# A change to a kernel

A Trainium2 kernel in raw Bass. Each change is traced through the code before it is run; then its result is given, and at the end why.

## The inputs

From the reference program:

~~~python
kernel_name = 'mk_xattn_ffn_d1_seqx_r8_eb4c59'
~~~

The reference program's inputs, by name, type and shape:

~~~text
x: float32 [8, 128, 512]
ctx_4096: float32 [8, 128, 512]
mask_BxSxS2_bk0: bool [8, 128, 128]
L0_xattn_position_bias: float32 [32, 128, 128]
L0_xattn_ln_weight: float32 [512]
L0_xattn_w_q: float32 [4096, 512]
L0_xattn_w_k: float32 [4096, 512]
L0_xattn_w_v: float32 [4096, 512]
L0_xattn_w_out: float32 [512, 4096]
L0_ffn_w_codes: int32 [512, 512]
L0_ffn_absmax: float32 [512, 8]
L0_ffn_W_a: float32 [512, 16]
L0_ffn_W_b: float32 [16, 512]
~~~

## The kernel

This version passes the check below. Parts that the changes do not touch are left out, as marked.

~~~python
from contextlib import ExitStack
import numpy as np
import concourse.bass as bass
from concourse import mybir
P = 128
B = 8
L = 128
D = 512
C = D // P
H = 32
DH = 128
G = 4
GROUPS = H // G
T = B * L
HT = T // 2
HB = B // 2
R = 16
LORA_SCALE = 32.0 / 16.0
EPS = 1e-5
MASKED = -3e38
QK = 2 * C * DH
OB = D + L
SLICE = C * D // GROUPS
# ... lines 24 to 26 left out
       0.7229568362236023, 1.0)
PROJ_FIRST = B + C + 4
PROJ_GROUP = 4 * G + B
PROJ_BANKS = 2
OUT_FIRST = 2 * C
OUT_HEAD = 2 + B
OUT_BANKS = 4
f32 = mybir.dt.float32
f32r = mybir.dt.float32r
bf16 = mybir.dt.bfloat16
i32 = mybir.dt.int32
u8 = mybir.dt.uint8
ALU = mybir.AluOpType
ACT = mybir.ActivationFunctionType
AX = mybir.AxisListType
def halves(h):
    return range(h * HB, (h + 1) * HB)
def xattn_ffn(nc, x_d, ctx_d, mask_d, lnw_d, qk_d, ob_d, wv_d, codes_d, absmax_d, wa_d, wb_d, out_d):
    with ExitStack() as ctx:
        def sb(name, shape, dt=f32):
            return ctx.enter_context(nc.sbuf_tensor(name, shape, dt))
        def sem(name):
            return ctx.enter_context(nc.semaphore(name))
        xn_hi = sb("xn_hi", [P, C, T], f32r)
        xn_lo = sb("xn_lo", [P, C, T], f32r)
        ctx_hi = sb("ctx_hi", [P, C, T], f32r)
        ctx_lo = sb("ctx_lo", [P, C, T], f32r)
        resid = sb("resid", [P, B, D])
        v = sb("v", [P, B, G * DH])
        qT = sb("qT", [P, T])
        kT = sb("kT", [P, T])
        qk_raw = sb("qk_raw", [P, 2, QK])
        qk_hi = sb("qk_hi", [P, 2, QK], f32r)
        qk_lo = sb("qk_lo", [P, 2, QK], f32r)
# ... lines 61 to 63 left out
        wv_raw = sb("wv_raw", [P, C, G * DH])
        wv_hi = sb("wv_hi", [P, C, G * DH], f32r)
        wv_lo = sb("wv_lo", [P, C, G * DH], f32r)
        bias = sb("bias", [P, 2, B, L])
        mask_add = sb("mask_add", [P, B, L], bf16)
# ... lines 69 to 72 left out
        w_ffn = sb("w_ffn", [P, C * D])
# ... lines 74 to 78 left out
        lnw = sb("lnw", [P, C])
# ... lines 80 to 83 left out
        row_valid = sb("row_valid", [P, B])
        stats = sb("stats", [P, B, 6])
        mean_var = sb("mean_var", [P, B, 2])
# ... lines 87 to 89 left out
        both = sb("both", [P, B])
        minus_half = sb("minus_half", [P, B])
        ctx_raw = v[:, :, :].rearrange("p b n -> p (b n)").rearrange("p (h c t) -> p h c t", h=2, c=C)
        mask_words = qk_raw[:, 1, 0:B * L // 4].bitcast(i32)
        mask_raw = mask_words.bitcast(u8).rearrange("p (b k) -> p b k", b=B)
        wa = bias[0:R, 1, 0:4, :].rearrange("p b k -> p (b k)")
        wb = bias[0:R, 1, 4:8, :].rearrange("p b k -> p (b k)")
        def stage(b):
            t = (p, pT)[b % 4 // 2]
            return t[:, (b % 2) * 4:(b % 2) * 4 + 4, :].rearrange("p b k -> p (b k)")
        def hidden(b):
            return bias[:, 0, (b % 2) * 4:(b % 2) * 4 + 4, :].rearrange("p b k -> p (b k)")
        proj_ps = [ctx.enter_context(nc.psum_tensor(f"proj_ps{i}", [P, D], f32)) for i in range(PROJ_BANKS)]
        out_ps = [ctx.enter_context(nc.psum_tensor(f"out_ps{i}", [P, D], f32)) for i in range(OUT_BANKS)]
        s_ps = [ctx.enter_context(nc.psum_tensor(f"s_ps{i}", [P, HB, L], f32)) for i in range(2)]
        ctx_loaded = [sem(f"ctx_loaded{i}") for i in range(2)]
        x_loaded = [sem(f"x_loaded{i}") for i in range(2)]
        mask_loaded = sem("mask_loaded")
        small_loaded = sem("small_loaded")
        qk_loaded = [sem(f"qk_loaded{i}") for i in range(2)]
        ob_loaded = [sem(f"ob_loaded{i}") for i in range(2)]
        wv_loaded = sem("wv_loaded")
        codes_loaded = sem("codes_loaded")
        stored = sem("stored")
        ctx_hi_done = sem("ctx_hi_done")
        ctx_lo_done = sem("ctx_lo_done")
        qk_hi_done = sem("qk_hi_done")
        qk_lo_done = sem("qk_lo_done")
        wo_hi_done = sem("wo_hi_done")
        wo_lo_done = sem("wo_lo_done")
        wv_hi_done = sem("wv_hi_done")
        wv_lo_done = sem("wv_lo_done")
        mask_done = sem("mask_done")
        bias_done = sem("bias_done")
        const_done = sem("const_done")
        proj_done = sem("proj_done")
        proj_drained = sem("proj_drained")
        out_done = sem("out_done")
        out_drained = sem("out_drained")
        scores_done = sem("scores_done")
# ... lines 130 to 135 left out
        p_read = sem("p_read")
        pT_done = sem("pT_done")
        attn_hi_done = sem("attn_hi_done")
        stats_done = sem("stats_done")
        norm_step = sem("norm_step")
        norm_done = sem("norm_done")
        staged = sem("staged")
# ... lines 143 to 150 left out
        def _(sp):
            def load_qk(h, slot):
                sp.dma_start(qk_raw[:, slot, :], qk_d[h]).then_inc(qk_loaded[slot], 16)
            def load_ob(h, slot):
                sp.dma_start(ob_raw[:, slot, :], ob_d[h]).then_inc(ob_loaded[slot], 16)
            def load_wv(g):
                sp.dma_start(wv_raw[:, :, :].rearrange("p c n -> p (c n)"), wv_d[g]).then_inc(wv_loaded, 16)
            def load_codes(g):
                sp.dma_start(codes[:, :], codes_d[g]).then_inc(codes_loaded, 16)
                for s in range(2):
                    sp.dma_start(absmax[64 * s:64 * s + 64, :],
                                 absmax_d[g, s].partition_broadcast(64)).then_inc(codes_loaded, 16)
            sp.dma_start(ctx_raw[:, 0, :, :], ctx_d[0]).then_inc(ctx_loaded[0], 16)
            load_wv(0)
            for hf in range(2):
                sp.dma_start(resid[:, hf * HB:(hf + 1) * HB, :],
                             x_d[hf * HB:(hf + 1) * HB].rearrange("b t d -> t b d")).then_inc(x_loaded[hf], 16)
                if hf == 0:
                    sp.dma_start(ctx_raw[:, 1, :, :], ctx_d[1]).then_inc(ctx_loaded[1], 16)
                    sp.dma_start(mask_words, mask_d).then_inc(mask_loaded, 16)
            sp.dma_start(lnw[:, :], lnw_d).then_inc(small_loaded, 16)
            sp.dma_start(wa, wa_d).then_inc(small_loaded, 16)
            sp.dma_start(wb, wb_d).then_inc(small_loaded, 16)
            load_qk(0, 0)
            load_ob(0, 0)
            load_ob(1, 1)
            load_codes(0)
# ... lines 178 to 185 left out
            def group(g, last):
                if not last:
                    sp.wait_ge(wv_lo_done, C * (g + 1))
                    load_wv(g + 1)
                for j in range(G):
                    h = G * g + j
                    if not (last and j + 4 >= G):
                        sp.wait_ge(qk_lo_done, h + 3)
                        load_qk(h + 4, j % 2)
                    if not (last and j + 3 >= G):
                        sp.wait_ge(wo_lo_done, h + 2)
                        sp.wait_ge(bias_done, h + 2)
                        load_ob(h + 3, (j + 1) % 2)
                if not last:
                    sp.wait_ge(decoded, g + 1)
                    load_codes(g + 1)
            with sp.Fori(0, GROUPS - 1) as g:
                group(g, False)
            group(GROUPS - 1, True)
            for b in range(B):
                sp.wait_ge(out_drained, OUT_BANKS + OUT_FIRST + OUT_HEAD * H + ffn_chain(b, 1) + 1)
                sp.dma_start(out_d[b], resid[:, b, :]).then_inc(stored, 16)
            sp.wait_ge(stored, 16 * B)
        @block.gpsimd
        def _(pool):
# ... lines 211 to 215 left out
            pool.wait_ge(ident_step, 1)
            pool.affine_select(out=ident[:, :], in_=ident[:, :], compare_op=ALU.not_equal, fill=1.0, base=0,
                               pattern=[[-1, P]], channel_multiplier=1).then_inc(const_done, 1)
            steps = [0]
            def norm(ins):
                ins.then_inc(norm_step, 1)
                steps[0] += 1
                pool.wait_ge(norm_step, steps[0])
# ... lines 224 to 268 left out
            def group(g, last):
                for j in range(G):
                    h = G * g + j
                    passed(p_done, 2 * h + 2)
                    if not (last and j == G - 1):
                        passed(ob_loaded[(j + 1) % 2], 16 * (2 * g + (j + 1) // 2 + 1))
                        make_bias((j + 1) % 2)
                    decode(g, j)
            with pool.Fori(0, GROUPS - 1) as g:
                group(g, False)
            group(GROUPS - 1, True)
            base = 2 * B
            for b in range(B):
                one = slice(b, b + 1)
                pool.wait_ge(stats_done, base + 2 * (b + 1))
                norm(pool.tensor_scalar(rms_a[:, one], mean_var[:, b, 1:2], EPS, None, ALU.add))
                pool.tensor_tensor(rstd[:, one], rms_a[:, one], minus_half[:, one], ALU.pow).then_inc(norm_done, 1)
        @block.scalar
        def _(act):
            def copy(out, in_, **kw):
                return act.activation(out, in_, ACT.Copy, **kw)
            def split_wv(c, source):
                copy(wv_hi[:, c, :], source).then_inc(wv_hi_done, 1)
            act.wait_ge(ctx_loaded[0], 16)
            for c in range(C):
                copy(ctx_hi[:, c, 0:HT], ctx_raw[:, 0, c, :]).then_inc(ctx_hi_done, 1)
            act.wait_ge(wv_loaded, 16)
            for c in range(C):
                split_wv(c, wv_raw[:, c, :])
            act.wait_ge(ctx_loaded[1], 16)
            for c in range(C):
                copy(ctx_hi[:, c, HT:T], ctx_raw[:, 1, c, :]).then_inc(ctx_hi_done, 1)
            def drain(n, bank, out, **kw):
                act.wait_ge(proj_done, n + 1)
                copy(out, proj_ps[bank][:, :], **kw).then_inc(proj_drained, 1)
            for b in range(HB):
                drain(b, b % 2, v[:, b, :])
            act.wait_ge(qk_loaded[0], 16)
            copy(qk_hi[:, 0, :], qk_raw[:, 0, :]).then_inc(qk_hi_done, 1)
            for b in range(HB, B):
                drain(b, b % 2, v[:, b, :])
            for c in range(C):
                drain(B + c, c % 2, w_ffn[:, c * D:(c + 1) * D], scale=LORA_SCALE)
            for hf in range(2):
                drain(B + C + hf, hf, kT[:, hf * HT:(hf + 1) * HT])
            act.wait_ge(qk_loaded[1], 16)
            copy(qk_hi[:, 1, :], qk_raw[:, 1, :]).then_inc(qk_hi_done, 1)
            act.wait_ge(small_loaded, 48)
            for hf in range(2):
# ... lines 318 to 327 left out
            def group(g, last):
                for j in range(G):
                    h = G * g + j
                    final = last and j == G - 1
                    n = PROJ_FIRST + PROJ_GROUP * g + 4 * j
                    for hf in range(2):
                        act.wait_ge(max_done, 2 * h + hf + 1)
                        for b in halves(hf):
                            e = act.activation(p[:, b, :], p[:, b, :], ACT.Exp, bias=neg_max[:, b:b + 1],
                                               accum_out=prob_sum[:, b:b + 1])
                        e.then_inc(exp_done, 1)
                    if not final:
                        for hf in range(2):
                            drain(n + hf, hf, qT[:, hf * HT:(hf + 1) * HT])
                        slot = (j + 1) % 2
                        act.wait_ge(ob_loaded[slot], 16 * (2 * g + (j + 1) // 2 + 1))
                        act.wait_ge(out_done, OUT_FIRST + OUT_HEAD * h)
                        copy(wo_hi[:, slot, :], ob_raw[:, slot, 0:D]).then_inc(wo_hi_done, 1)
                        drain(n + 2, 0, kT[:, 0:HT])
                    for hf in range(2):
                        act.wait_ge(out_done, OUT_FIRST + OUT_HEAD * h + hf + 1)
                        copy(attn_hi[:, hf * HT:(hf + 1) * HT],
                             out_ps[(2 * j + hf) % OUT_BANKS][:, :]).then_inc(attn_hi_done, 1)
                    if not final:
                        drain(n + 3, 1, kT[:, HT:T])
                    if not (last and j + 3 >= G):
                        slot = (j + 1) % 2
                        act.wait_ge(qk_loaded[slot], 16 * (2 * g + (j + 3) // 2 + 1))
                        copy(qk_hi[:, slot, :], qk_raw[:, slot, :]).then_inc(qk_hi_done, 1)
                    if not last:
                        if j == 0:
                            act.wait_ge(wv_loaded, 16 * (g + 2))
                        for c in ((0, 1), (2,), (3,), ())[j]:
                            split_wv(c, wv_raw[:, c, :])
                    else:
                        act.wait_ge(decoded, GROUPS if j == G - 1 else GROUPS - 1)
                        split_wv(j, w_ffn[:, j * D:(j + 1) * D])
                    if not last and j == G - 1:
                        for b in range(B):
                            drain(n + 4 + b, b % 2, v[:, b, :])
            with act.Fori(0, GROUPS - 1) as g:
                group(g, False)
            group(GROUPS - 1, True)
            for b in range(B):
                act.wait_ge(out_done, OUT_FIRST + OUT_HEAD * H + ffn_chain(b, 0) + 1)
                copy(xn_hi[:, :, b * L:(b + 1) * L],
                     out_ps[ffn_chain(b, 0) % OUT_BANKS][:, :].rearrange("p (c t) -> p c t", c=C)).then_inc(attn_hi_done, 1)
        @block.vector
        def _(dve):
            def lo(out, whole, hi):
                return dve.tensor_tensor(out, whole, hi.bitcast(f32), ALU.subtract)
            def out_count(h):
                return OUT_FIRST + OUT_HEAD * h
            dve.memset(neg_max[:, :], 0.0).then_inc(out_drained, OUT_BANKS)
            dve.memset(row_scale[:, :], 0.0).then_inc(p_read, 2)
            dve.memset(recip[:, :], 0.0).then_inc(pT_done, 2)
            dve.wait_ge(ctx_loaded[0], 16)
            for c in range(C):
                dve.wait_ge(ctx_hi_done, c + 1)
                lo(ctx_lo[:, c, 0:HT], ctx_raw[:, 0, c, :], ctx_hi[:, c, 0:HT]).then_inc(ctx_lo_done, 1)
            for c in range(C):
                dve.wait_ge(wv_hi_done, c + 1)
                lo(wv_lo[:, c, :], wv_raw[:, c, :], wv_hi[:, c, :]).then_inc(wv_lo_done, 1)
            def tile_stats(b, before):
                dve.bn_stats(stats[:, b, :], resid[:, b, :]).then_inc(stats_done, 1)
                dve.wait_ge(stats_done, before + 1)
                dve.bn_aggr(mean_var[:, b, :], stats[:, b, :]).then_inc(stats_done, 1)
            dve.wait_ge(x_loaded[0], 16)
            for b in halves(0):
                tile_stats(b, 2 * b)
            for c in range(C):
                dve.wait_ge(ctx_hi_done, C + c + 1)
                lo(ctx_lo[:, c, HT:T], ctx_raw[:, 1, c, :], ctx_hi[:, c, HT:T]).then_inc(ctx_lo_done, 1)
            dve.wait_ge(x_loaded[1], 16)
            for b in halves(1):
                tile_stats(b, 2 * b)
            dve.wait_ge(qk_hi_done, 1)
            lo(qk_lo[:, 0, :], qk_raw[:, 0, :], qk_hi[:, 0, :]).then_inc(qk_lo_done, 1)
            dve.wait_ge(mask_loaded, 16)
            dve.tensor_scalar(mask_add[:, :, :], mask_raw, 1.0, -MASKED, ALU.subtract, ALU.mult).then_inc(mask_done, 1)
            dve.tensor_reduce(row_valid[:, :], mask_raw, AX.X, ALU.max).then_inc(mask_done, 1)
            for b in range(B):
                if b % HB == 0:
                    dve.wait_ge(norm_done, b // HB + 1)
                if b == HB:
                    dve.wait_ge(out_done, C)
                dve.tensor_scalar(stage(b), resid[:, b, :], mean_var[:, b, 0:1], both[:, b:b + 1],
                                  ALU.subtract, ALU.mult).then_inc(staged, 1)
                if b >= 2:
                    dve.wait_ge(hidden_added, b - 1)
                dve.tensor_scalar(hidden(b), resid[:, b, :], mean_var[:, b, 0:1], rstd[:, b:b + 1],
                                  ALU.subtract, ALU.mult).then_inc(hidden_done, 1)
                if b % HB == HB - 1:
                    hf = b // HB
                    for c in range(C):
                        dve.wait_ge(attn_hi_done, C * hf + c + 1)
                        dve.scalar_tensor_tensor(
                            xn_lo[:, c, hf * HT:(hf + 1) * HT], out_ps[c][:, :], lnw[:, c:c + 1],
                            xn_hi[:, c, hf * HT:(hf + 1) * HT].bitcast(f32), ALU.mult, ALU.subtract,
                        ).then_inc(out_drained, 1)
            dve.wait_ge(qk_hi_done, 2)
            lo(qk_lo[:, 1, :], qk_raw[:, 1, :], qk_hi[:, 1, :]).then_inc(qk_lo_done, 1)
            dve.wait_ge(wo_hi_done, 1)
            lo(wo_lo[:, 0, :], ob_raw[:, 0, 0:D], wo_hi[:, 0, :]).then_inc(wo_lo_done, 1)
            def group(g, last):
                for j in range(G):
# ... lines 434 to 467 left out
                    for hf in range(2):
                        dve.wait_ge(attn_hi_done, 2 * C + 2 * h + hf + 1)
                        at = slice(hf * HT, (hf + 1) * HT)
                        lo(attn_lo[:, at], out_ps[(2 * j + hf) % OUT_BANKS][:, :],
                           attn_hi[:, at]).then_inc(out_drained, 1)
                    for b in range(B):
                        dve.wait_ge(out_done, out_count(h) + 2 + b + 1)
                        if b == 0:
                            dve.wait_ge(out_drained, OUT_BANKS + out_count(h) + 2)
                        dve.tensor_tensor(resid[:, b, :], out_ps[(2 * j + 2 + b) % OUT_BANKS][:, :],
                                          resid[:, b, :], ALU.add).then_inc(out_drained, 1)
                        if final:
                            dve.wait_ge(out_drained, OUT_BANKS + out_count(h) + 2 + b + 1)
                            tile_stats(b, 2 * B + 2 * b)
                            if 1 <= b < B - 1:
                                ffn_norm(b - 1)
                    if not last:
                        for c in ((0, 1), (2,), (3,), ())[j]:
                            dve.wait_ge(wv_hi_done, C * (g + 1) + c + 1)
                            lo(wv_lo[:, c, :], wv_raw[:, c, :], wv_hi[:, c, :]).then_inc(wv_lo_done, 1)
                    else:
                        dve.wait_ge(wv_hi_done, C * GROUPS + j + 1)
                        lo(wv_lo[:, j, :], w_ffn[:, j * D:(j + 1) * D], wv_hi[:, j, :]).then_inc(wv_lo_done, 1)
            def ffn_norm(b):
                dve.wait_ge(norm_done, 2 + b + 1)
                if b >= 4:
                    dve.wait_ge(out_done, out_count(H) + ffn_chain(b - 4, 0) + 1)
                dve.tensor_scalar(stage(b), resid[:, b, :], mean_var[:, b, 0:1], rstd[:, b:b + 1],
                                  ALU.subtract, ALU.mult).then_inc(staged, 1)
            with dve.Fori(0, GROUPS - 1) as g:
                group(g, False)
            group(GROUPS - 1, True)
            def ffn_lo(b):
                n = ffn_chain(b, 0)
                dve.wait_ge(attn_hi_done, 2 * C + 2 * H + b + 1)
                at = slice(b * L, (b + 1) * L)
                lo(xn_lo[:, :, at], out_ps[n % OUT_BANKS][:, :].rearrange("p (c t) -> p c t", c=C),
                   xn_hi[:, :, at]).then_inc(out_drained, 1)
            ffn_lo(0)
            for b in range(B):
                if b + 1 < B:
                    ffn_lo(b + 1)
                n = ffn_chain(b, 1)
                dve.wait_ge(out_done, out_count(H) + n + 1)
                dve.tensor_tensor(resid[:, b, :], out_ps[n % OUT_BANKS][:, :], resid[:, b, :],
                                  ALU.add).then_inc(out_drained, 1)
                if b < 2:
                    ffn_norm(B - 2 + b)
        @block.tensor
        def _(pe):
            def three(out, pairs, sem_done):
                n = 3 * len(pairs)
                i = 0
                for (l_hi, l_lo), (r_hi, r_lo) in pairs:
                    for l, r in ((l_hi, r_hi), (l_hi, r_lo), (l_lo, r_hi)):
                        m = pe.matmul(out, l, r, start=(i == 0), stop=(i == n - 1))
                        i += 1
                m.then_inc(sem_done, 1)
            def proj_bank(n, bank, first=False):
                if not first:
                    pe.wait_ge(proj_drained, n - PROJ_BANKS + 1)
                return proj_ps[bank][:, :]
            def values(n, b, first=False):
                at = slice(b * L, (b + 1) * L)
                three(proj_bank(n, b % 2, first),
                      [((ctx_hi[:, c, at], ctx_lo[:, c, at]), (wv_hi[:, c, :], wv_lo[:, c, :])) for c in range(C)],
                      proj_done)
            def project(n, slot, which, hf):
                a_hi, a_lo = ((xn_hi, xn_lo), (ctx_hi, ctx_lo))[which]
                at = slice(hf * HT, (hf + 1) * HT)
                def w(t, c):
                    k = (which * C + c) * DH
                    return t[:, slot, k:k + DH]
                three(proj_bank(n, hf),
                      [((w(qk_hi, c), w(qk_lo, c)), (a_hi[:, c, at], a_lo[:, c, at])) for c in range(C)],
                      proj_done)
            def out_bank(n_bank, count):
                pe.wait_ge(out_drained, count)
                return out_ps[n_bank]
            pe.wait_ge(ctx_lo_done, C)
            pe.wait_ge(wv_lo_done, C)
            for b in range(B):
                if b == HB:
                    pe.wait_ge(ctx_lo_done, 2 * C)
                values(b, b, first=b < 2)
            pe.wait_ge(small_loaded, 48)
            for c in range(C):
                pe.matmul(proj_bank(B + c, c % 2), wa[:, c * P:(c + 1) * P], wb, start=True,
                          stop=True).then_inc(proj_done, 1)
            pe.wait_ge(qk_lo_done, 1)
            for hf in range(2):
                project(B + C + hf, 0, 1, hf)
            pe.wait_ge(const_done, 2)
            for hf in range(2):
                pe.wait_ge(staged, HB * (hf + 1))
                for c in range(C):
                    bank = out_bank(c, C * hf + c + 1)
                    for i, b in enumerate(halves(hf)):
                        t = pe.transpose(bank[:, i * P:(i + 1) * P], stage(b)[:, c * P:(c + 1) * P], ident[:, :])
                    t.then_inc(out_done, 1)
            pe.wait_ge(out_drained, OUT_BANKS + OUT_FIRST)
            for hf in range(2):
                project(B + C + 2 + hf, 0, 0, hf)
            def group(g, last):
                for j in range(G):
                    h = G * g + j
                    final = last and j == G - 1
                    n = PROJ_FIRST + PROJ_GROUP * g + 4 * j
                    m = OUT_FIRST + OUT_HEAD * h
                    pe.wait_ge(proj_drained, n)
                    pe.wait_ge(pT_done, 2 * h + 2)
                    for hf in range(2):
                        for i, b in enumerate(halves(hf)):
                            at = slice(b * L, (b + 1) * L)
                            s = pe.matmul(s_ps[hf][:, i, :], qT[:, at], kT[:, at], start=True, stop=True)
                        s.then_inc(scores_done, 1)
                    if not final:
                        slot = (j + 1) % 2
                        pe.wait_ge(qk_lo_done, h + 2)
                        project(n, slot, 0, 0)
                        project(n + 1, slot, 0, 1)
                        project(n + 2, slot, 1, 0)
                    for hf in range(2):
                        pe.wait_ge(p_done, 2 * h + hf + 1)
                        for i, b in enumerate(halves(hf)):
                            t = pe.transpose(s_ps[hf][:, i, :], p[:, b, :], ident[:, :])
                        t.then_inc(p_read, 1)
                    for hf in range(2):
                        pe.wait_ge(pT_done, 2 * h + hf + 1 + 2)
                        bank = out_bank((2 * j + hf) % OUT_BANKS, m + hf + 1)
                        for i, b in enumerate(halves(hf)):
                            o = pe.matmul(bank[:, i * L:(i + 1) * L], v[:, b, j * DH:(j + 1) * DH], pT[:, b, :],
                                          start=True, stop=True)
                        o.then_inc(out_done, 1)
                    if not final:
                        project(n + 3, (j + 1) % 2, 1, 1)
                    if not last and j == G - 1:
                        pe.wait_ge(wv_lo_done, C * (g + 2))
                        for b in range(B):
                            values(n + 4 + b, b)
                    pe.wait_ge(wo_lo_done, h + 1)
                    for b in range(B):
                        if b % HB == 0:
                            pe.wait_ge(out_drained, OUT_BANKS + m + b // HB + 1)
                        at = slice(b * L, (b + 1) * L)
                        bank = out_bank((2 * j + 2 + b) % OUT_BANKS, m + 2 + b + 1)
                        three(bank[:, :], [((attn_hi[:, at], attn_lo[:, at]), (wo_hi[:, j % 2, :], wo_lo[:, j % 2, :]))],
                              out_done)
            with pe.Fori(0, GROUPS - 1) as g:
                group(g, False)
            group(GROUPS - 1, True)
            end = OUT_FIRST + OUT_HEAD * H
            def ffn_transpose(b):
                n = ffn_chain(b, 0)
                pe.wait_ge(staged, B + b + 1)
                bank = out_bank(n % OUT_BANKS, end + n + 1)
                for c in range(C):
                    t = pe.transpose(bank[:, c * P:(c + 1) * P], stage(b)[:, c * P:(c + 1) * P], ident[:, :])
                t.then_inc(out_done, 1)
            def ffn_product(b):
                n = ffn_chain(b, 1)
                at = slice(b * L, (b + 1) * L)
                pe.wait_ge(out_drained, OUT_BANKS + end + ffn_chain(b, 0) + 1)
                bank = out_ps[n % OUT_BANKS]
                three(bank[:, :], [((xn_hi[:, c, at], xn_lo[:, c, at]), (wv_hi[:, c, :], wv_lo[:, c, :]))
                                   for c in range(C)], out_done)
            ffn_transpose(0)
# ... lines 635 to 637 left out
                if b == 0:
                    pe.wait_ge(wv_lo_done, C * (GROUPS + 1))
                ffn_product(b)
def ffn_chain(b, product):
    if product:
        return 2 * b + 2 if b < B - 1 else 2 * b + 1
    return 2 * b - 1 if b else 0
def kernel(x, ctx_4096, mask_BxSxS2_bk0, L0_xattn_position_bias, L0_xattn_ln_weight, L0_xattn_w_q, L0_xattn_w_k,
           L0_xattn_w_v, L0_xattn_w_out, L0_ffn_w_codes, L0_ffn_absmax, L0_ffn_W_a, L0_ffn_W_b):
    import concourse.bacc as bacc
# ... lines 648 to 672 left out
    ins = [nc.dram_tensor(name, a.shape, mybir.dt.from_np(a.dtype), kind="ExternalInput").ap()
           for name, a in data.items()]
    out = nc.dram_tensor("out_dram", (B, L, D), f32, kind="ExternalOutput").ap()
# ... lines 676 to 679 left out
~~~

## The check

Each version is built for the chip and then run in the instruction-level simulator with its race detector on. The run must end, and the outputs must be finite and agree with the reference within bounds. A version can fail by a data race, a semaphore race, a deadlock, NaN or inf, wrong values, a read of memory that it has not written, or a refusal by the build. The simulator fills memory that was never written with NaN and refuses most reads of bytes that still belong to an earlier tile. The race detector takes semaphore waits and drains, with what follows from them, as order. Queue order serves between TensorE's matmuls and transposes, except in the row-tile case below; on another engine it does not order a compute instruction's write after an earlier compute instruction's read, whatever the distance. It also counts as data races, when nothing orders them, two engines on one PSUM bank and 32-partition quadrant, reads included; two matmuls from different row tiles of one tiling mode into one bank and quadrant; and two Pool instructions in which different Q7 cores both read or both write the same 16 partitions, the cores being counted from each operand's start partition. A wait on an engine's compute instruction covers its earlier compute instructions. Most reads of SBUF or PSUM bytes last written under another tensor's name are refused, padding included.

## Change 1, to the kernel above

~~~diff
--- before.py
+++ after.py
@@ -27,9 +27,11 @@
        0.7229568362236023, 1.0)
 PROJ_FIRST = B + C + 4
 PROJ_GROUP = 4 * G + B
+PROJ_END = PROJ_FIRST + PROJ_GROUP * (GROUPS - 1) + 4 * (G - 1)
 PROJ_BANKS = 2
 OUT_FIRST = 2 * C
 OUT_HEAD = 2 + B
+OUT_END = OUT_FIRST + OUT_HEAD * H
 OUT_BANKS = 4
 f32 = mybir.dt.float32
 f32r = mybir.dt.float32r
@@ -97,12 +99,15 @@
         def stage(b):
             t = (p, pT)[b % 4 // 2]
             return t[:, (b % 2) * 4:(b % 2) * 4 + 4, :].rearrange("p b k -> p (b k)")
+        def xT(b):
+            return (qT, kT)[b % 4 // 2][:, b % 2 * D:(b % 2 + 1) * D]
         def hidden(b):
             return bias[:, 0, (b % 2) * 4:(b % 2) * 4 + 4, :].rearrange("p b k -> p (b k)")
         proj_ps = [ctx.enter_context(nc.psum_tensor(f"proj_ps{i}", [P, D], f32)) for i in range(PROJ_BANKS)]
         out_ps = [ctx.enter_context(nc.psum_tensor(f"out_ps{i}", [P, D], f32)) for i in range(OUT_BANKS)]
         s_ps = [ctx.enter_context(nc.psum_tensor(f"s_ps{i}", [P, HB, L], f32)) for i in range(2)]
-        ctx_loaded = [sem(f"ctx_loaded{i}") for i in range(2)]
+        ctx_loaded = [sem(f"ctx_loaded{i}") for i in range(C)]
+        keys_loaded = sem("keys_loaded")
         x_loaded = [sem(f"x_loaded{i}") for i in range(2)]
         mask_loaded = sem("mask_loaded")
         small_loaded = sem("small_loaded")
@@ -111,6 +116,8 @@
         wv_loaded = sem("wv_loaded")
         codes_loaded = sem("codes_loaded")
         stored = sem("stored")
+        keys_hi_done = sem("keys_hi_done")
+        keys_lo_done = sem("keys_lo_done")
         ctx_hi_done = sem("ctx_hi_done")
         ctx_lo_done = sem("ctx_lo_done")
         qk_hi_done = sem("qk_hi_done")
@@ -136,6 +143,9 @@
         p_read = sem("p_read")
         pT_done = sem("pT_done")
         attn_hi_done = sem("attn_hi_done")
+        xT_hi_done = sem("xT_hi_done")
+        xT_done = sem("xT_done")
+        xT_lo_done = sem("xT_lo_done")
         stats_done = sem("stats_done")
         norm_step = sem("norm_step")
         norm_done = sem("norm_done")
@@ -160,18 +170,21 @@
                 for s in range(2):
                     sp.dma_start(absmax[64 * s:64 * s + 64, :],
                                  absmax_d[g, s].partition_broadcast(64)).then_inc(codes_loaded, 16)
-            sp.dma_start(ctx_raw[:, 0, :, :], ctx_d[0]).then_inc(ctx_loaded[0], 16)
+            keys = slice(C * DH, QK)
+            sp.dma_start(qk_raw[:, 0, keys], qk_d[0, :, keys]).then_inc(keys_loaded, 16)
+            for c in range(C):
+                sp.dma_start(ctx_raw[:, 0, c, :], ctx_d[0, :, c]).then_inc(ctx_loaded[c], 16)
             load_wv(0)
+            for c in range(C):
+                sp.dma_start(ctx_raw[:, 1, c, :], ctx_d[1, :, c]).then_inc(ctx_loaded[c], 16)
             for hf in range(2):
                 sp.dma_start(resid[:, hf * HB:(hf + 1) * HB, :],
                              x_d[hf * HB:(hf + 1) * HB].rearrange("b t d -> t b d")).then_inc(x_loaded[hf], 16)
-                if hf == 0:
-                    sp.dma_start(ctx_raw[:, 1, :, :], ctx_d[1]).then_inc(ctx_loaded[1], 16)
-                    sp.dma_start(mask_words, mask_d).then_inc(mask_loaded, 16)
             sp.dma_start(lnw[:, :], lnw_d).then_inc(small_loaded, 16)
             sp.dma_start(wa, wa_d).then_inc(small_loaded, 16)
             sp.dma_start(wb, wb_d).then_inc(small_loaded, 16)
-            load_qk(0, 0)
+            sp.dma_start(qk_raw[:, 0, 0:C * DH], qk_d[0, :, 0:C * DH]).then_inc(qk_loaded[0], 16)
+            sp.dma_start(mask_words, mask_d).then_inc(mask_loaded, 16)
             load_ob(0, 0)
             load_ob(1, 1)
             load_codes(0)
@@ -203,7 +216,7 @@
                 group(g, False)
             group(GROUPS - 1, True)
             for b in range(B):
-                sp.wait_ge(out_drained, OUT_BANKS + OUT_FIRST + OUT_HEAD * H + ffn_chain(b, 1) + 1)
+                sp.wait_ge(out_drained, OUT_BANKS + OUT_END + b + 1)
                 sp.dma_start(out_d[b], resid[:, b, :]).then_inc(stored, 16)
             sp.wait_ge(stored, 16 * B)
         @block.gpsimd
@@ -216,6 +229,10 @@
             pool.wait_ge(ident_step, 1)
             pool.affine_select(out=ident[:, :], in_=ident[:, :], compare_op=ALU.not_equal, fill=1.0, base=0,
                                pattern=[[-1, P]], channel_multiplier=1).then_inc(const_done, 1)
+            for c in range(C):
+                pool.wait_ge(wv_hi_done, c + 1)
+                pool.tensor_tensor(wv_lo[:, c, :], wv_raw[:, c, :], wv_hi[:, c, :].bitcast(f32),
+                                   ALU.subtract).then_inc(wv_lo_done, 1)
             steps = [0]
             def norm(ins):
                 ins.then_inc(norm_step, 1)
@@ -277,40 +294,50 @@
             with pool.Fori(0, GROUPS - 1) as g:
                 group(g, False)
             group(GROUPS - 1, True)
-            base = 2 * B
+            def xT_low(b):
+                pool.wait_ge(xT_hi_done, b + 1)
+                pool.wait_ge(xT_done, b + 1)
+                at = slice(b * L, (b + 1) * L)
+                pool.tensor_tensor(xn_lo[:, :, at], xT(b).rearrange("p (c t) -> p c t", c=C),
+                                   xn_hi[:, :, at].bitcast(f32), ALU.subtract).then_inc(xT_lo_done, 1)
             for b in range(B):
                 one = slice(b, b + 1)
-                pool.wait_ge(stats_done, base + 2 * (b + 1))
+                pool.wait_ge(stats_done, 2 * B + 2 * (b + 1))
                 norm(pool.tensor_scalar(rms_a[:, one], mean_var[:, b, 1:2], EPS, None, ALU.add))
                 pool.tensor_tensor(rstd[:, one], rms_a[:, one], minus_half[:, one], ALU.pow).then_inc(norm_done, 1)
+            for b in range(B):
+                xT_low(b)
         @block.scalar
         def _(act):
             def copy(out, in_, **kw):
                 return act.activation(out, in_, ACT.Copy, **kw)
             def split_wv(c, source):
                 copy(wv_hi[:, c, :], source).then_inc(wv_hi_done, 1)
-            act.wait_ge(ctx_loaded[0], 16)
-            for c in range(C):
-                copy(ctx_hi[:, c, 0:HT], ctx_raw[:, 0, c, :]).then_inc(ctx_hi_done, 1)
-            act.wait_ge(wv_loaded, 16)
-            for c in range(C):
-                split_wv(c, wv_raw[:, c, :])
-            act.wait_ge(ctx_loaded[1], 16)
-            for c in range(C):
-                copy(ctx_hi[:, c, HT:T], ctx_raw[:, 1, c, :]).then_inc(ctx_hi_done, 1)
             def drain(n, bank, out, **kw):
                 act.wait_ge(proj_done, n + 1)
                 copy(out, proj_ps[bank][:, :], **kw).then_inc(proj_drained, 1)
+            keys = slice(C * DH, QK)
+            act.wait_ge(keys_loaded, 16)
+            copy(qk_hi[:, 0, keys], qk_raw[:, 0, keys]).then_inc(keys_hi_done, 1)
+            for c in range(C):
+                act.wait_ge(ctx_loaded[c], 16)
+                copy(ctx_hi[:, c, 0:HT], ctx_raw[:, 0, c, :]).then_inc(ctx_hi_done, 1)
+            act.wait_ge(wv_loaded, 16)
+            for c in range(C):
+                split_wv(c, wv_raw[:, c, :])
+            drain(0, 0, kT[:, 0:HT])
+            for c in range(C):
+                act.wait_ge(ctx_loaded[c], 32)
+                copy(ctx_hi[:, c, HT:T], ctx_raw[:, 1, c, :]).then_inc(ctx_hi_done, 1)
             for b in range(HB):
-                drain(b, b % 2, v[:, b, :])
+                drain(1 + b, (1 + b) % 2, v[:, b, :])
             act.wait_ge(qk_loaded[0], 16)
-            copy(qk_hi[:, 0, :], qk_raw[:, 0, :]).then_inc(qk_hi_done, 1)
+            copy(qk_hi[:, 0, 0:C * DH], qk_raw[:, 0, 0:C * DH]).then_inc(qk_hi_done, 1)
+            drain(HB + 1, 1, kT[:, HT:T])
             for b in range(HB, B):
-                drain(b, b % 2, v[:, b, :])
-            for c in range(C):
-                drain(B + c, c % 2, w_ffn[:, c * D:(c + 1) * D], scale=LORA_SCALE)
-            for hf in range(2):
-                drain(B + C + hf, hf, kT[:, hf * HT:(hf + 1) * HT])
+                drain(2 + b, b % 2, v[:, b, :])
+            for c in range(C):
+                drain(B + 2 + c, c % 2, w_ffn[:, c * D:(c + 1) * D], scale=LORA_SCALE)
             act.wait_ge(qk_loaded[1], 16)
             copy(qk_hi[:, 1, :], qk_raw[:, 1, :]).then_inc(qk_hi_done, 1)
             act.wait_ge(small_loaded, 48)
@@ -343,13 +370,12 @@
                         act.wait_ge(ob_loaded[slot], 16 * (2 * g + (j + 1) // 2 + 1))
                         act.wait_ge(out_done, OUT_FIRST + OUT_HEAD * h)
                         copy(wo_hi[:, slot, :], ob_raw[:, slot, 0:D]).then_inc(wo_hi_done, 1)
-                        drain(n + 2, 0, kT[:, 0:HT])
+                        for hf in range(2):
+                            drain(n + 2 + hf, hf, kT[:, hf * HT:(hf + 1) * HT])
                     for hf in range(2):
                         act.wait_ge(out_done, OUT_FIRST + OUT_HEAD * h + hf + 1)
                         copy(attn_hi[:, hf * HT:(hf + 1) * HT],
                              out_ps[(2 * j + hf) % OUT_BANKS][:, :]).then_inc(attn_hi_done, 1)
-                    if not final:
-                        drain(n + 3, 1, kT[:, HT:T])
                     if not (last and j + 3 >= G):
                         slot = (j + 1) % 2
                         act.wait_ge(qk_loaded[slot], 16 * (2 * g + (j + 3) // 2 + 1))
@@ -369,9 +395,14 @@
                 group(g, False)
             group(GROUPS - 1, True)
             for b in range(B):
-                act.wait_ge(out_done, OUT_FIRST + OUT_HEAD * H + ffn_chain(b, 0) + 1)
-                copy(xn_hi[:, :, b * L:(b + 1) * L],
-                     out_ps[ffn_chain(b, 0) % OUT_BANKS][:, :].rearrange("p (c t) -> p c t", c=C)).then_inc(attn_hi_done, 1)
+                act.wait_ge(proj_done, PROJ_END + b + 1)
+                bank = proj_ps[b % 2][:, :]
+                copy(xn_hi[:, :, b * L:(b + 1) * L], bank.rearrange("p (c t) -> p c t", c=C)).then_inc(xT_hi_done, 1)
+                if b >= 4:
+                    act.wait_ge(xT_lo_done, b - 3)
+                copy(xT(b), bank).then_inc(xT_done, 1)
+                act.wait_ge(xT_done, b + 1)
+                act.sem_inc(proj_drained, 1)
         @block.vector
         def _(dve):
             def lo(out, whole, hi):
@@ -381,50 +412,48 @@
             dve.memset(neg_max[:, :], 0.0).then_inc(out_drained, OUT_BANKS)
             dve.memset(row_scale[:, :], 0.0).then_inc(p_read, 2)
             dve.memset(recip[:, :], 0.0).then_inc(pT_done, 2)
-            dve.wait_ge(ctx_loaded[0], 16)
-            for c in range(C):
-                dve.wait_ge(ctx_hi_done, c + 1)
-                lo(ctx_lo[:, c, 0:HT], ctx_raw[:, 0, c, :], ctx_hi[:, c, 0:HT]).then_inc(ctx_lo_done, 1)
-            for c in range(C):
-                dve.wait_ge(wv_hi_done, c + 1)
-                lo(wv_lo[:, c, :], wv_raw[:, c, :], wv_hi[:, c, :]).then_inc(wv_lo_done, 1)
             def tile_stats(b, before):
                 dve.bn_stats(stats[:, b, :], resid[:, b, :]).then_inc(stats_done, 1)
                 dve.wait_ge(stats_done, before + 1)
                 dve.bn_aggr(mean_var[:, b, :], stats[:, b, :]).then_inc(stats_done, 1)
-            dve.wait_ge(x_loaded[0], 16)
-            for b in halves(0):
-                tile_stats(b, 2 * b)
+            keys = slice(C * DH, QK)
+            dve.wait_ge(keys_hi_done, 1)
+            lo(qk_lo[:, 0, keys], qk_raw[:, 0, keys], qk_hi[:, 0, keys]).then_inc(keys_lo_done, 1)
+            for c in range(C):
+                dve.wait_ge(ctx_hi_done, c + 1)
+                lo(ctx_lo[:, c, 0:HT], ctx_raw[:, 0, c, :], ctx_hi[:, c, 0:HT]).then_inc(ctx_lo_done, 1)
             for c in range(C):
                 dve.wait_ge(ctx_hi_done, C + c + 1)
                 lo(ctx_lo[:, c, HT:T], ctx_raw[:, 1, c, :], ctx_hi[:, c, HT:T]).then_inc(ctx_lo_done, 1)
-            dve.wait_ge(x_loaded[1], 16)
-            for b in halves(1):
-                tile_stats(b, 2 * b)
-            dve.wait_ge(qk_hi_done, 1)
-            lo(qk_lo[:, 0, :], qk_raw[:, 0, :], qk_hi[:, 0, :]).then_inc(qk_lo_done, 1)
-            dve.wait_ge(mask_loaded, 16)
-            dve.tensor_scalar(mask_add[:, :, :], mask_raw, 1.0, -MASKED, ALU.subtract, ALU.mult).then_inc(mask_done, 1)
-            dve.tensor_reduce(row_valid[:, :], mask_raw, AX.X, ALU.max).then_inc(mask_done, 1)
+            for hf in range(2):
+                dve.wait_ge(x_loaded[hf], 16)
+                for b in halves(hf):
+                    tile_stats(b, 2 * b)
+            for hf in range(2):
+                dve.wait_ge(norm_done, hf + 1)
+                if hf == 1:
+                    dve.wait_ge(out_done, C)
+                for b in halves(hf):
+                    dve.tensor_scalar(stage(b), resid[:, b, :], mean_var[:, b, 0:1], both[:, b:b + 1],
+                                      ALU.subtract, ALU.mult).then_inc(staged, 1)
+                if hf == 0:
+                    dve.wait_ge(qk_hi_done, 1)
+                    lo(qk_lo[:, 0, 0:C * DH], qk_raw[:, 0, 0:C * DH], qk_hi[:, 0, 0:C * DH]).then_inc(qk_lo_done, 1)
+                    dve.wait_ge(mask_loaded, 16)
+                    dve.tensor_scalar(mask_add[:, :, :], mask_raw, 1.0, -MASKED, ALU.subtract,
+                                      ALU.mult).then_inc(mask_done, 1)
+                    dve.tensor_reduce(row_valid[:, :], mask_raw, AX.X, ALU.max).then_inc(mask_done, 1)
+                for c in range(C):
+                    dve.wait_ge(attn_hi_done, C * hf + c + 1)
+                    dve.scalar_tensor_tensor(
+                        xn_lo[:, c, hf * HT:(hf + 1) * HT], out_ps[c][:, :], lnw[:, c:c + 1],
+                        xn_hi[:, c, hf * HT:(hf + 1) * HT].bitcast(f32), ALU.mult, ALU.subtract,
+                    ).then_inc(out_drained, 1)
             for b in range(B):
-                if b % HB == 0:
-                    dve.wait_ge(norm_done, b // HB + 1)
-                if b == HB:
-                    dve.wait_ge(out_done, C)
-                dve.tensor_scalar(stage(b), resid[:, b, :], mean_var[:, b, 0:1], both[:, b:b + 1],
-                                  ALU.subtract, ALU.mult).then_inc(staged, 1)
                 if b >= 2:
                     dve.wait_ge(hidden_added, b - 1)
                 dve.tensor_scalar(hidden(b), resid[:, b, :], mean_var[:, b, 0:1], rstd[:, b:b + 1],
                                   ALU.subtract, ALU.mult).then_inc(hidden_done, 1)
-                if b % HB == HB - 1:
-                    hf = b // HB
-                    for c in range(C):
-                        dve.wait_ge(attn_hi_done, C * hf + c + 1)
-                        dve.scalar_tensor_tensor(
-                            xn_lo[:, c, hf * HT:(hf + 1) * HT], out_ps[c][:, :], lnw[:, c:c + 1],
-                            xn_hi[:, c, hf * HT:(hf + 1) * HT].bitcast(f32), ALU.mult, ALU.subtract,
-                        ).then_inc(out_drained, 1)
             dve.wait_ge(qk_hi_done, 2)
             lo(qk_lo[:, 1, :], qk_raw[:, 1, :], qk_hi[:, 1, :]).then_inc(qk_lo_done, 1)
             dve.wait_ge(wo_hi_done, 1)
@@ -470,6 +499,9 @@
                         at = slice(hf * HT, (hf + 1) * HT)
                         lo(attn_lo[:, at], out_ps[(2 * j + hf) % OUT_BANKS][:, :],
                            attn_hi[:, at]).then_inc(out_drained, 1)
+                    if last:
+                        dve.wait_ge(wv_hi_done, C * GROUPS + j + 1)
+                        lo(wv_lo[:, j, :], w_ffn[:, j * D:(j + 1) * D], wv_hi[:, j, :]).then_inc(wv_lo_done, 1)
                     for b in range(B):
                         dve.wait_ge(out_done, out_count(h) + 2 + b + 1)
                         if b == 0:
@@ -479,40 +511,26 @@
                         if final:
                             dve.wait_ge(out_drained, OUT_BANKS + out_count(h) + 2 + b + 1)
                             tile_stats(b, 2 * B + 2 * b)
-                            if 1 <= b < B - 1:
+                            if b >= 1:
                                 ffn_norm(b - 1)
                     if not last:
                         for c in ((0, 1), (2,), (3,), ())[j]:
                             dve.wait_ge(wv_hi_done, C * (g + 1) + c + 1)
                             lo(wv_lo[:, c, :], wv_raw[:, c, :], wv_hi[:, c, :]).then_inc(wv_lo_done, 1)
-                    else:
-                        dve.wait_ge(wv_hi_done, C * GROUPS + j + 1)
-                        lo(wv_lo[:, j, :], w_ffn[:, j * D:(j + 1) * D], wv_hi[:, j, :]).then_inc(wv_lo_done, 1)
             def ffn_norm(b):
                 dve.wait_ge(norm_done, 2 + b + 1)
                 if b >= 4:
-                    dve.wait_ge(out_done, out_count(H) + ffn_chain(b - 4, 0) + 1)
+                    dve.wait_ge(proj_done, PROJ_END + b - 4 + 1)
                 dve.tensor_scalar(stage(b), resid[:, b, :], mean_var[:, b, 0:1], rstd[:, b:b + 1],
                                   ALU.subtract, ALU.mult).then_inc(staged, 1)
             with dve.Fori(0, GROUPS - 1) as g:
                 group(g, False)
             group(GROUPS - 1, True)
-            def ffn_lo(b):
-                n = ffn_chain(b, 0)
-                dve.wait_ge(attn_hi_done, 2 * C + 2 * H + b + 1)
-                at = slice(b * L, (b + 1) * L)
-                lo(xn_lo[:, :, at], out_ps[n % OUT_BANKS][:, :].rearrange("p (c t) -> p c t", c=C),
-                   xn_hi[:, :, at]).then_inc(out_drained, 1)
-            ffn_lo(0)
+            ffn_norm(B - 1)
             for b in range(B):
-                if b + 1 < B:
-                    ffn_lo(b + 1)
-                n = ffn_chain(b, 1)
-                dve.wait_ge(out_done, out_count(H) + n + 1)
-                dve.tensor_tensor(resid[:, b, :], out_ps[n % OUT_BANKS][:, :], resid[:, b, :],
+                dve.wait_ge(out_done, OUT_END + b + 1)
+                dve.tensor_tensor(resid[:, b, :], out_ps[b % OUT_BANKS][:, :], resid[:, b, :],
                                   ALU.add).then_inc(out_drained, 1)
-                if b < 2:
-                    ffn_norm(B - 2 + b)
         @block.tensor
         def _(pe):
             def three(out, pairs, sem_done):
@@ -541,22 +559,40 @@
                 three(proj_bank(n, hf),
                       [((w(qk_hi, c), w(qk_lo, c)), (a_hi[:, c, at], a_lo[:, c, at])) for c in range(C)],
                       proj_done)
+            def first_keys():
+                i = 0
+                for c in range(C):
+                    pe.wait_ge(ctx_lo_done, c + 1)
+                    k = (C + c) * DH
+                    w_hi, w_lo = (t[:, 0, k:k + DH] for t in (qk_hi, qk_lo))
+                    for l, r in ((w_hi, ctx_hi), (w_hi, ctx_lo), (w_lo, ctx_hi)):
+                        m = pe.matmul(proj_ps[0][:, :], l, r[:, c, 0:HT], start=(i == 0), stop=(i == 3 * C - 1))
+                        i += 1
+                m.then_inc(proj_done, 1)
+            def scores(h, n):
+                pe.wait_ge(proj_drained, n)
+                pe.wait_ge(pT_done, 2 * h + 2)
+                for hf in range(2):
+                    for i, b in enumerate(halves(hf)):
+                        at = slice(b * L, (b + 1) * L)
+                        s = pe.matmul(s_ps[hf][:, i, :], qT[:, at], kT[:, at], start=True, stop=True)
+                    s.then_inc(scores_done, 1)
             def out_bank(n_bank, count):
                 pe.wait_ge(out_drained, count)
                 return out_ps[n_bank]
-            pe.wait_ge(ctx_lo_done, C)
+            pe.wait_ge(keys_lo_done, 1)
+            first_keys()
             pe.wait_ge(wv_lo_done, C)
-            for b in range(B):
-                if b == HB:
-                    pe.wait_ge(ctx_lo_done, 2 * C)
-                values(b, b, first=b < 2)
+            for b in range(HB):
+                values(1 + b, b, first=b == 0)
+            pe.wait_ge(ctx_lo_done, 2 * C)
+            project(HB + 1, 0, 1, 1)
+            for b in range(HB, B):
+                values(2 + b, b)
             pe.wait_ge(small_loaded, 48)
             for c in range(C):
-                pe.matmul(proj_bank(B + c, c % 2), wa[:, c * P:(c + 1) * P], wb, start=True,
+                pe.matmul(proj_bank(B + 2 + c, c % 2), wa[:, c * P:(c + 1) * P], wb, start=True,
                           stop=True).then_inc(proj_done, 1)
-            pe.wait_ge(qk_lo_done, 1)
-            for hf in range(2):
-                project(B + C + hf, 0, 1, hf)
             pe.wait_ge(const_done, 2)
             for hf in range(2):
                 pe.wait_ge(staged, HB * (hf + 1))
@@ -565,8 +601,9 @@
                     for i, b in enumerate(halves(hf)):
                         t = pe.transpose(bank[:, i * P:(i + 1) * P], stage(b)[:, c * P:(c + 1) * P], ident[:, :])
                     t.then_inc(out_done, 1)
-            pe.wait_ge(out_drained, OUT_BANKS + OUT_FIRST)
+            pe.wait_ge(qk_lo_done, 1)
             for hf in range(2):
+                pe.wait_ge(out_drained, OUT_BANKS + C * (hf + 1))
                 project(B + C + 2 + hf, 0, 0, hf)
             def group(g, last):
                 for j in range(G):
@@ -574,19 +611,11 @@
                     final = last and j == G - 1
                     n = PROJ_FIRST + PROJ_GROUP * g + 4 * j
                     m = OUT_FIRST + OUT_HEAD * h
-                    pe.wait_ge(proj_drained, n)
-                    pe.wait_ge(pT_done, 2 * h + 2)
-                    for hf in range(2):
-                        for i, b in enumerate(halves(hf)):
-                            at = slice(b * L, (b + 1) * L)
-                            s = pe.matmul(s_ps[hf][:, i, :], qT[:, at], kT[:, at], start=True, stop=True)
-                        s.then_inc(scores_done, 1)
                     if not final:
                         slot = (j + 1) % 2
                         pe.wait_ge(qk_lo_done, h + 2)
-                        project(n, slot, 0, 0)
-                        project(n + 1, slot, 0, 1)
-                        project(n + 2, slot, 1, 0)
+                        for k in range(4):
+                            project(n + k, slot, k // 2, k % 2)
                     for hf in range(2):
                         pe.wait_ge(p_done, 2 * h + hf + 1)
                         for i, b in enumerate(halves(hf)):
@@ -600,11 +629,7 @@
                                           start=True, stop=True)
                         o.then_inc(out_done, 1)
                     if not final:
-                        project(n + 3, (j + 1) % 2, 1, 1)
-                    if not last and j == G - 1:
-                        pe.wait_ge(wv_lo_done, C * (g + 2))
-                        for b in range(B):
-                            values(n + 4 + b, b)
+                        scores(h + 1, n + 4)
                     pe.wait_ge(wo_lo_done, h + 1)
                     for b in range(B):
                         if b % HB == 0:
@@ -613,22 +638,24 @@
                         bank = out_bank((2 * j + 2 + b) % OUT_BANKS, m + 2 + b + 1)
                         three(bank[:, :], [((attn_hi[:, at], attn_lo[:, at]), (wo_hi[:, j % 2, :], wo_lo[:, j % 2, :]))],
                               out_done)
+                    if not last and j == G - 1:
+                        pe.wait_ge(wv_lo_done, C * (g + 2))
+                        for b in range(B):
+                            values(n + 4 + b, b)
+            scores(0, PROJ_FIRST)
             with pe.Fori(0, GROUPS - 1) as g:
                 group(g, False)
             group(GROUPS - 1, True)
-            end = OUT_FIRST + OUT_HEAD * H
             def ffn_transpose(b):
-                n = ffn_chain(b, 0)
                 pe.wait_ge(staged, B + b + 1)
-                bank = out_bank(n % OUT_BANKS, end + n + 1)
+                bank = proj_bank(PROJ_END + b, b % 2)
                 for c in range(C):
                     t = pe.transpose(bank[:, c * P:(c + 1) * P], stage(b)[:, c * P:(c + 1) * P], ident[:, :])
-                t.then_inc(out_done, 1)
+                t.then_inc(proj_done, 1)
             def ffn_product(b):
-                n = ffn_chain(b, 1)
                 at = slice(b * L, (b + 1) * L)
-                pe.wait_ge(out_drained, OUT_BANKS + end + ffn_chain(b, 0) + 1)
-                bank = out_ps[n % OUT_BANKS]
+                pe.wait_ge(xT_lo_done, b + 1)
+                bank = out_bank(b % OUT_BANKS, OUT_END + b + 1)
                 three(bank[:, :], [((xn_hi[:, c, at], xn_lo[:, c, at]), (wv_hi[:, c, :], wv_lo[:, c, :]))
                                    for c in range(C)], out_done)
             ffn_transpose(0)
@@ -638,10 +665,6 @@
                 if b == 0:
                     pe.wait_ge(wv_lo_done, C * (GROUPS + 1))
                 ffn_product(b)
-def ffn_chain(b, product):
-    if product:
-        return 2 * b + 2 if b < B - 1 else 2 * b + 1
-    return 2 * b - 1 if b else 0
 def kernel(x, ctx_4096, mask_BxSxS2_bk0, L0_xattn_position_bias, L0_xattn_ln_weight, L0_xattn_w_q, L0_xattn_w_k,
            L0_xattn_w_v, L0_xattn_w_out, L0_ffn_w_codes, L0_ffn_absmax, L0_ffn_W_a, L0_ffn_W_b):
     import concourse.bacc as bacc
~~~

### Trace

1. The diff, in order.
 - Constants: `PROJ_END`, `OUT_END`; `xT(b)` views qT/kT.
 - Semaphores: `ctx_loaded` becomes C entries, each taking two loads; `keys_loaded`, `keys_hi_done`, `keys_lo_done` and three `xT_*` are new.
 - SP: the key half of qk_raw slot 0 loads first, ctx loads per chunk, mask after the query half; the output waits count `OUT_BANKS + OUT_END + b + 1`.
 - Pool: the first wv_lo split moves here, and the final xn_lo as `xT_low`.
 - Act: the drains are renumbered; drain 0 is kT's first half, and the tail reads proj_ps.
 - DVE: prologue reordered, `ffn_lo` dropped, wv_lo moved earlier in the last group.
 - PE: `first_keys`, `scores`; values renumbered, FFN transposes moved to proj_ps.
 - `ffn_chain` is removed.

2. The ctx loads. SP issues `sp.dma_start(ctx_raw[:, 0, c, :], ctx_d[0, :, c]).then_inc(ctx_loaded[c], 16)` for c = 0..3, then `load_wv(0)`, then `sp.dma_start(ctx_raw[:, 1, c, :], ctx_d[1, :, c]).then_inc(ctx_loaded[c], 16)`. No SP wait stands between the two loops. For c = 0 two DMAs are thus in flight together, each adding 16 to `ctx_loaded[0]`.
 The consumer is `act.wait_ge(ctx_loaded[c], 16)`, then `copy(ctx_hi[:, c, 0:HT], ctx_raw[:, 0, c, :])`. Can the second load's increments meet that threshold? The Trainium skill's DMA page, on why a DMA increments by 16, says that completion increments of two DMAs sharing one semaphore can together fill a threshold before the earlier one has landed, and asks for one semaphore per in-flight slot. It also says that completion is not FIFO per issuing engine.
 So 16 can be reached by the second load, or by a mix. Nothing on Act or SP closes it: Act has waited only on `keys_loaded` beforehand. The later `act.wait_ge(ctx_loaded[c], 32)` needs both and is sound, but it comes after the first use.

3. Is sharing used elsewhere below the total? `small_loaded` gets three increments and is waited on at 48, the total. `stored` is waited on at 16 * B, the total. `x_loaded[hf]` has one load each. In the group, `qk_loaded[slot]` reloads only after `sp.wait_ge(qk_lo_done, h + 3)`, which follows the earlier load's use; the printed `wv_loaded` reloads wait on `wv_lo_done`. Only `ctx_loaded[c]` has a partial threshold with two loads outstanding. The old form had one semaphore per half, so this exposure is new. It is a wait that different increments can meet.

4. Key split in the prologue. `keys_loaded` has one increment and is waited on at 16. Act writes qk_hi's key half, and DVE after `keys_hi_done` writes qk_lo's key half. The query half has its own load, with `qk_loaded[0]` at 16 and `qk_hi_done` 1. Columns are disjoint, and both halves are written before `project(B + C + 2 + hf, 0, 0, hf)`. This is sound.

5. Pool's wv_lo. It waits `wv_hi_done` c + 1, reads wv_raw and wv_hi, both SBUF, and writes wv_lo. All operands start at partition 0, so the Q7 cores keep their own partitions. The reload waits wv_lo_done >= 4. Operands are legal and the order is closed.

6. Proj banks in the prologue. `first_keys` writes `proj_ps[0]`, and proj_done becomes 1. `values` is untouched: it calls `three(proj_bank(n, b % 2, first), ...)`. The new call `values(1 + b, b, first=b == 0)` with b = 0 gives n = 1, bank 0, and no wait on `proj_drained`.
 Act meanwhile runs `drain(0, 0, kT[:, 0:HT])`, which waits proj_done >= 1 and reads bank 0. PE has waited only `wv_lo_done` C, which comes from Pool after wv_hi. Act's drain follows the wv_hi copies, and nothing tells PE that it finished. A [128, 512] f32 tensor is exactly one 2 KiB bank, so PE's write of bank 0 and Act's read of it are unordered.

7. The same mismatch continues. `drain(1 + b, (1 + b) % 2, ...)` for b = 0 reads bank 1, while n = 1 was written to bank 0. `values(2, 1)` writes bank 1 after proj_drained >= 1, unordered with Act's read for n = 1. If that read came early, bank 1 would be unwritten; if late, v[:, 0] would hold another batch's values. For b = 3, n = 4 is in bank 1, and Act drains bank 0. The later calls agree: `project(HB + 1, 0, 1, 1)` uses bank 1 with `drain(HB + 1, 1, ...)`, and `values(2 + b, b)` pairs with `drain(2 + b, b % 2, ...)`.

8. ctx_raw under v. v[:, 0:4] covers ctx_raw half 0. The drains into it follow values, which follow ctx_lo_done 4 through `first_keys`. v[:, 4:8] follows ctx_lo_done 8. Both aliases close.

9. Group body. For n = 16 at g = 0, j = 0, PE projects 16..19 on banks 0, 1, 0, 1, and Act drains all four in that order. qT is overwritten after proj_done 17, which follows the scores on PE. `scores(h + 1, n + 4)` waits proj_drained 20. For j = 3 the values now come after the out products; Act reaches their drains after attn_hi, which needs only the earlier out_done counts. No cycle appears in the printed lines; parts of Pool and DVE groups are left out.

10. Tail. PROJ_END = 16 + 24 * 7 + 12 = 196, the number of projections before the FFN. Transpose b uses bank b % 2 after proj_drained 195 + b, and Act reads the same bank. Act's two reads precede `act.sem_inc(proj_drained, 1)`, guarded by `act.wait_ge(xT_done, b + 1)`. Reuse of xT(b) from b = 4 waits xT_lo_done b - 3. Pool reads SBUF only. `out_bank(b % OUT_BANKS, OUT_END + b + 1)` with OUT_END = 328 gives the usual four-slot reuse. The tail holds.

11. Weighing. Two faults stand on every schedule: the shared `ctx_loaded[c]` with a wait at 16, and the unordered bank 0 accesses in step 6. The ctx wait is the second thing Act waits for, before any projection exists, so it is met first. The PSUM conflict comes behind it and would be the failure if the detector treated the two loads of one queue as ordered. The forecast is a failure by a semaphore race, with the data race close behind.

Verdict before the run: it fails with a semaphore race (chance of passing: 2 in 100).

### Result

The version failed with a semaphore race.

~~~text
SemaphoreRace: Activation (I-676) waits for semaphore $100 ctx_loaded0 >= 16, which can be met by SP (I-53) (incremented it to 16) and also by SP (I-58) (incremented it to 32): on hardware the wait may pass after either.
~~~

## Trying a fix

Steps 2 and 3 found it: Activation's `act.wait_ge(ctx_loaded[c], 16)` on `ctx_loaded0` ($100) can be met by SP's I-53 or I-58, the half 0 and half 1 loads of chunk 0. Separate semaphores keep the chunked loading. The bank mismatch of steps 6 and 7 is mended too.

~~~diff
--- before.py
+++ after.py
@@ -107,5 +107,5 @@
         out_ps = [ctx.enter_context(nc.psum_tensor(f"out_ps{i}", [P, D], f32)) for i in range(OUT_BANKS)]
         s_ps = [ctx.enter_context(nc.psum_tensor(f"s_ps{i}", [P, HB, L], f32)) for i in range(2)]
-        ctx_loaded = [sem(f"ctx_loaded{i}") for i in range(C)]
+        ctx_loaded = [sem(f"ctx_loaded{i}") for i in range(2 * C)]
         keys_loaded = sem("keys_loaded")
         x_loaded = [sem(f"x_loaded{i}") for i in range(2)]
@@ -177,5 +177,5 @@
             load_wv(0)
             for c in range(C):
-                sp.dma_start(ctx_raw[:, 1, c, :], ctx_d[1, :, c]).then_inc(ctx_loaded[c], 16)
+                sp.dma_start(ctx_raw[:, 1, c, :], ctx_d[1, :, c]).then_inc(ctx_loaded[C + c], 16)
             for hf in range(2):
                 sp.dma_start(resid[:, hf * HB:(hf + 1) * HB, :],
@@ -328,5 +328,5 @@
             drain(0, 0, kT[:, 0:HT])
             for c in range(C):
-                act.wait_ge(ctx_loaded[c], 32)
+                act.wait_ge(ctx_loaded[C + c], 16)
                 copy(ctx_hi[:, c, HT:T], ctx_raw[:, 1, c, :]).then_inc(ctx_hi_done, 1)
             for b in range(HB):
@@ -548,5 +548,5 @@
             def values(n, b, first=False):
                 at = slice(b * L, (b + 1) * L)
-                three(proj_bank(n, b % 2, first),
+                three(proj_bank(n, n % 2, first),
                       [((ctx_hi[:, c, at], ctx_lo[:, c, at]), (wv_hi[:, c, :], wv_lo[:, c, :])) for c in range(C)],
                       proj_done)
~~~

Each context load now owns a semaphore whose total is 16. With `n % 2`, projection 1 takes the unused bank 1, projections 2 to 4 alternate as Act's drains do, and group calls keep their banks because `n + 4` is even there. Four more semaphores must fit. The main risk is the left-out Pool prologue: DVE now needs `norm_done` 2 before any `hidden_done`, which deadlocks if Pool interleaves them. A pass is somewhat likelier than not. Chance of passing: 66 in 100.

The patched version passed the check.

The pass confirms that the patched version meets the check; it was not run on a chip. The separate semaphores cure the fault, add no wait and keep the chunked loads, at four more semaphores. The `n % 2` hunk was not run alone, so its need rests on the code. The forecast's Pool deadlock, raised as a risk in left-out lines, did not occur.

## Why change 1 failed

The deciding rule is the check's: a wait must not be satisfiable by different increments unless order separates them. Among DMA increments, one that the wait does not count is safe only if ordered after the wait or after the counted increments.

The Trainium skill's DMA page gives the hardware ground, cited in step 2. Before the change each half had its own semaphore.

A run on a chip could go wrong as well: that page reports stale partitions observed on trn2 from such sharing.

The trace in hindsight. The forecast was right. Step 2 decided it, and step 3 marked the exposure as new; the result confirms both for `ctx_loaded0`.

The second fault, in steps 6 and 7, was not shown by any run, since the semaphore race stopped the failing version. The code bears it out: `values` chose its bank by `b % 2` while the renumbered drains of projections 1 to 4 chose theirs by the projection's number. The patched version mends it with `n % 2`.

Step 9's finding of no cycle was limited to printed lines, with parts of the groups left out. The pass of the patched version showed no deadlock there.

To carry over. When several loads share a semaphore, check each wait below the total: if a DMA that the wait does not count is ordered neither after that wait nor after the increments that it counts, the threshold does not prove that the counted loads have landed.
